# A change to a kernel

A Trainium2 kernel in raw Bass. Each change is traced through the code before it is run; then its result is given, and at the end why.

## The inputs

The reference program's inputs, by name, type and shape:

~~~text
x: float32 [16, 256, 512]
ctx_2048: float32 [16, 256, 512]
mask_BxS2_bf1: bool [16, 256]
L0_xattn_theta_w: float32 [128, 256]
L0_xattn_theta_b: float32 [128]
L0_xattn_phi_w: float32 [128, 256]
L0_xattn_phi_b: float32 [128]
L0_xattn_g_w: float32 [128, 256]
L0_xattn_g_b: float32 [128]
L0_xattn_w_w: float32 [256, 128]
L0_xattn_w_b: float32 [256]
L0_xattn_bn_gamma: float32 [256]
L0_xattn_bn_beta: float32 [256]
L0_xattn_bn_mean: float32 [256]
L0_xattn_bn_var: float32 [256]
L1_xattn_Wq: float32 [512, 512]
L1_xattn_Wk: float32 [512, 512]
L1_xattn_Wv: float32 [512, 512]
L1_xattn_Wo: float32 [512, 512]
L1_xattn_ln_gamma: float32 [512]
L1_xattn_ln_beta: float32 [512]
L1_xattn_gate: float32 [1]
~~~

## The kernel

This version passes the check below. Parts that the changes do not touch are left out, as marked.

~~~python
from contextlib import ExitStack
import concourse.bass as bass
from concourse import mybir
F32 = mybir.dt.float32
F32R = mybir.dt.float32r
U8 = mybir.dt.uint8
ALU = mybir.AluOpType
ACT = mybir.ActivationFunctionType
AX = mybir.AxisListType
P = 128
LN_EPS = 1e-5
BN_EPS = 1e-5
def two_layer_cross_attention(
    nc, x, ctx2, mask, wpgT, thT, ww, cols, pgb, wkT, wqT, wvT, woT, mask_bias, out,
):
    B, C, N = x.shape
    CI = thT.shape[1]
    H = 16
    DH = N // H
    KC = C // P
    KN = N // P
    G = H // 4
    RQ = 3 * DH
    R_MASK, R_M = RQ, RQ + 1
    R_ALL = RQ + 3
    SCALE = float(DH) ** -0.5
    assert C == 256 and N == 512 and CI == P and DH == 32
    V_THB, V_GAM, V_BET, V_MEAN, V_VAR, V_WB, V_LG, V_LB, V_GATE = 0, 1, 3, 5, 7, 9, 11, 15, 19
    NV = 20
    with ExitStack() as ctx:
        def sb(name, shape, dt=F32):
            return ctx.enter_context(nc.sbuf_tensor(name, shape, dt))
        def bank(name):
            return ctx.enter_context(nc.psum_tensor(name, [P, 512], F32))
        per = {}
        def sem(name, each_sample):
            s = ctx.enter_context(nc.semaphore(name))
            per[name] = each_sample
            return (s, name)
        def after(eng, s, sample, k):
            value = per[s[1]] * sample + k
            if isinstance(value, int) and value <= 0:
                return
            eng.wait_ge(s[0], value)
        def after_plain(eng, s, sample, k):
            if not isinstance(sample, int):
                eng.wait_ge(vec_in[0], 48)
            after(eng, s, sample, k)
# ... lines 49 to 70 left out
        pg32 = sb("pg32", [P, KN, 2 * CI])
# ... lines 72 to 77 left out
        x1 = sb("x1", [P, KC, N])
# ... lines 79 to 81 left out
        qst = sb("qst", [P, H, C], F32R)
# ... lines 83 to 102 left out
        ST = [bank("ST0"), bank("ST1")]
        PV = bank("PV")
        CB = [bank("C0"), bank("C1")]
        DB = [bank("D0"), bank("D1")]
        EB = bank("E")
        SB = [(DB + ST)[n % 4] if n < 10 else ST[n % 2] for n in range(H)]
# ... lines 109 to 112 left out
        ident_set = sem("ident_set", 0)
        qst_set = sem("qst_set", 0)
        mask_done = sem("mask_done", 0)
        setup_v = sem("setup_v", 0)
        setup_bn = sem("setup_bn", 0)
        setup_g = sem("setup_g", 0)
        gate_done = sem("gate_done", 0)
        w_high = sem("w_high", 0)
        w_low = sem("w_low", 0)
        wk_low = sem("wk_low", 0)
        small_high = sem("small_high", 0)
        small_low = sem("small_low", 0)
        ww_scaled = sem("ww_scaled", 0)
        wwT_full = sem("wwT_full", 0)
        wwT_done = sem("wwT_done", 0)
        bias_stored = sem("bias_stored", 0)
        HALF_IN = (2 * 5 + 1) * 16
# ... lines 130 to 134 left out
        pg_full, th_full, aT_full = sem("pg_full", 2), sem("th_full", 1), sem("aT_full", 2)
# ... lines 136 to 139 left out
        pg32_done, pgH_done, pgL_done = sem("pg32_done", 2), sem("pgH_done", 2), sem("pgL_done", 2)
# ... lines 141 to 146 left out
        QH_done, QL_done = sem("QH_done", 2), sem("QL_done", 2)
        V_done = sem("V_done", 2)
        max_done, mH_done, mL_done = sem("max_done", H), sem("mH_done", 2), sem("mL_done", 2)
        pts_done = sem("pts_done", H)
        exp_done, rec_done, o32_done = sem("exp_done", H), sem("rec_done", G), sem("o32_done", G)
        oH_done, oL_done, out_done = sem("oH_done", 2), sem("oL_done", 2), sem("out_done", 2)
        res_done = sem("res_done", 1)
        st6_done, mv_done, ve_done, rstd_done, xhat_done = (
            sem("st6_done", 2), sem("mv_done", 5), sem("ve_done", 1), sem("rstd_done", 1), sem("xhat_done", 2))
        nmean_done, shift_done = sem("nmean_done", 1), sem("shift_done", 1)
        xH_done, xL_done = sem("xH_done", 1), sem("xL_done", 1)
        cH_done, cL_done = sem("cH_done", 1), sem("cL_done", 1)
        small = pg32[:, :, :].rearrange("p a b -> p (a b)")
        s_wpg = small[:, 0:512].rearrange("p (k n) -> p k n", k=KC)
        s_th = small[:, 512:768].rearrange("p (k n) -> p k n", k=KC)
        s_ww = small[:, 768:1024].rearrange("p (k n) -> p k n", k=KC)
        stage = [
            [(0, KN, pt[:, 0:4, :])],
            [(0, KN, pt[:, 4:8, :])],
            [(0, 2, res[:, :, :]), (2, KN, pts[:, :, :].rearrange("p (k a) c -> p k (a c)", k=2))],
            [(0, KN, pt[:, 0:4, :])],
        ]
        CUT = [sum(len(stage[m]) for m in range(n + 1)) for n in range(4)]
        big = [(wk, wkT), (wq, wqT), (wv, wvT), (wo, woT)]
        STN = [8 * (k // 8) + 2 * (k % 4) + (k % 8) // 4 for k in range(H)]
        block = ctx.enter_context(nc.Block())
        @block.sync
        def _(sp):
            def load_c(s):
                after_plain(sp, aT_full, s, 0)
                sp.dma_start(cin[:, :, :], ctx2[s].rearrange("(k p) n -> p k n", p=P)).then_inc(c_in[0], 16)
            def load_x(s):
                after_plain(sp, x1_done, s, 0)
                after_plain(sp, xL_done, s, 0)
                sp.dma_start(xin[:, :, :], x[s].rearrange("(k p) n -> p k n", p=P)).then_inc(x_in[0], 16)
            def low_rows(s, half, dst, low, row, done):
                after_plain(sp, done, s, half + 1)
                d = dst[:, :, :].rearrange("p (f j g) t -> p f j g t", f=2, j=4)
                for j in range(4):
                    sp.dma_start(d[row:row + DH, half, j, :, :].bitcast(F32),
                                 low[DH * j:DH * j + DH, 2 * half:2 * half + 2, :].bitcast(F32)
                                 ).then_inc(half_in[half][0], 16)
            def high_again(s, half, dst, row, moved):
                after_plain(sp, moved[half], s, 4)
                sp.dma_start(dst[row:row + DH, 8 * half:8 * half + 8, :].bitcast(F32),
                             dst[0:DH, 8 * half:8 * half + 8, :].bitcast(F32)).then_inc(half_in[half][0], 16)
            def stack_k(s, half):
                after_plain(sp, ST_full, s, 8 * half - 8)
                if isinstance(s, int) and s == 0 and half == 0:
                    sp.wait_ge(bias_stored[0], 16)
                    sp.wait_ge(stack_set[0], 1)
                sp.dma_start(kst[R_MASK:R_MASK + 1, 8 * half:8 * half + 8, :].bitcast(F32),
                             mask_bias[s].rearrange("(o n) -> o n", o=1).unsqueeze(1).to_broadcast([1, 8, C])
                             ).then_inc(half_in[half][0], 16)
                low_rows(s, half, kst, ks[:, 1, :, :], 2 * DH, KL_done)
                high_again(s, half, kst, DH, k_moved)
            def stack_q(s, half):
                low_rows(s, half, qst, qs[:, 1, :, :], DH, QL_done)
                high_again(s, half, qst, 2 * DH, q_moved)
            def load_weight(n):
                for k0, k1, place in stage[n]:
                    sp.dma_start(place, big[n][1][k0 * P:k1 * P, :].rearrange("(k p) n -> p k n", p=P)
                                 ).then_inc(stage_in[n][0], 16)
            load_c(0)
            sp.dma_start(small[:, 0:512], wpgT.rearrange("(k p) n -> p k n", p=P)).then_inc(stage_in[4][0], 16)
            load_x(0)
            sp.dma_start(vec[:, :], cols).then_inc(vec_in[0], 16)
# ... lines 214 to 218 left out
                load_weight(n)
            sp.wait_ge(setup_v[0], 1)
            sp.dma_start(mask_bias, mask_row[:, :].bitcast(F32)).then_inc(bias_stored[0], 16)
            load_c(1)
            sp.wait_ge(w_high[0], 1)
            sp.wait_ge(wk_low[0], 1)
            load_weight(3)
            def turn(cb, nb, pb):
                if pb is not None and cb is not None:
                    load_c(pb)
                if nb is not None:
                    stack_k(nb, 0)
                    if pb is not None:
                        load_x(pb)
                    stack_q(nb, 0)
                    stack_k(nb, 1)
                    stack_q(nb, 1)
                    for half in range(2):
                        for a, s in enumerate((mH_done, mL_done)):
                            after_plain(sp, s, nb, half + 1)
                            sp.dma_start(qst[R_M + a:R_M + a + 1, 8 * half:8 * half + 8, :].bitcast(F32),
                                         mrow[:, a, :].bitcast(F32)).then_inc(mrow_in[0], 16)
                if cb is not None:
                    after_plain(sp, out_done, cb, 2)
                    sp.dma_start(out[cb].rearrange("(k p) n -> p k n", p=P), res[:, :, :]).then_inc(stored[0], 16)
            turn(None, 0, 1)
            turn(0, 1, 2)
            with sp.Fori(1, B - 2) as i:
# ... lines 247 to 251 left out
        def _(pool):
            pool.memset(ident[:, :], 0.0).then_inc(ident_set[0], 1)
            pool.memset(ones[:, :], 1.0).then_inc(const_done[0], 1)
            pool.memset(neg_half[:, :], -0.5).then_inc(const_done[0], 1)
            pool.wait_ge(ident_set[0], 1)
            pool.affine_select(out=ident[:, :], in_=ident[:, :], compare_op=ALU.not_equal, fill=1.0,
                               base=0, pattern=[[-1, P]], channel_multiplier=1).then_inc(const_done[0], 1)
            def make_rstd(s):
                after(pool, ve_done, s, 1)
                pool.tensor_tensor(rstd[:, :], var_eps[:, :], neg_half[:, :], ALU.pow).then_inc(rstd_done[0], 1)
                after(pool, rstd_done, s, 1)
                after(pool, nmean_done, s, 1)
                pool.tensor_tensor(nshift[:, :], nmean[:, :], rstd[:, :], ALU.mult).then_inc(shift_done[0], 1)
            def x_low(s):
                after(pool, xH_done, s, 1)
                pool.tensor_tensor(xs[:, 1, :], xin[:, :, :].rearrange("p k n -> p (k n)"),
                                   xs[:, 0, :].bitcast(F32), ALU.subtract).then_inc(xL_done[0], 1)
            def c_low(s):
                after(pool, cH_done, s, 1)
                pool.tensor_tensor(cs[:, 1, :], cin[:, :, :].rearrange("p k n -> p (k n)"),
                                   cs[:, 0, :].bitcast(F32), ALU.subtract).then_inc(cL_done[0], 1)
            pool.wait_ge(const_done[0], 3)
            pool.memset(kst[RQ:P, :, :].bitcast(F32), -1.0).then_inc(stack_set[0], 1)
            pool.wait_ge(stack_set[0], 1)
            make_rstd(0)
            x_low(0)
            pool.wait_ge(setup_bn[0], 1)
            pool.tensor_tensor(bn_tmp[:, :], bn_scale[:, :], neg_half[:, :], ALU.pow).then_inc(setup_g[0], 1)
            def phi_g_low(s):
                for i in range(2):
                    after(pool, pgH_done, s, i + 1)
                    src = pg32[:, 2 * i:2 * i + 2, :].rearrange("p m (w c) -> p m w c", w=2)
                    pool.tensor_tensor(gpv[:, 2 * i:2 * i + 2, :, 1, :], src,
                                       gpv[:, 2 * i:2 * i + 2, :, 0, :].bitcast(F32),
                                       ALU.subtract).then_inc(pgL_done[0], 1)
            def cut_low(n):
                pool.wait_ge(w_high[0], CUT[n])
                w = big[n][0]
                for k0, k1, place in stage[n]:
                    pool.tensor_tensor(w[:, 1, k0:k1, :], place, w[:, 0, k0:k1, :].bitcast(F32),
                                       ALU.subtract).then_inc(w_low[0], 1)
            phi_g_low(0)
            def turn(cb, nb, pb):
                def out_low(i):
                    after(pool, oH_done, cb, i + 1)
                    pool.tensor_tensor(os_[:, 1, 2 * i:2 * i + 2, :], o32[:, 2 * i:2 * i + 2, :],
                                       os_[:, 0, 2 * i:2 * i + 2, :].bitcast(F32),
                                       ALU.subtract).then_inc(oL_done[0], 1)
                if cb is None:
                    for n in range(1, 4):
                        cut_low(n)
                else:
                    for k in range(H if nb is not None else 0):
                        after(pool, exp_done, cb, k + 1)
                        if k % 4 == 0:
                            after(pool, PV_full, cb, k // 4)
                        pool.tensor_tensor(pts[:, k % 4, :], pt[:, k % 8, 0:C], pt[:, k % 8, C:2 * C],
                                           ALU.add).then_inc(pts_done[0], 1)
                        if k == 11:
                            out_low(0)
                    if nb is None:
                        out_low(0)
                    out_low(1)
                if pb is not None:
                    make_rstd(pb)
                    c_low(pb)
                    x_low(pb)
                    phi_g_low(pb)
# ... lines 320 to 326 left out
        def _(act):
            def x_high(s):
                after(act, x_in, s, 16)
                after(act, Q_full, s, 0)
                act.activation(xs[:, 0, :], xin[:, :, :].rearrange("p k n -> p (k n)"), ACT.Copy).then_inc(xH_done[0], 1)
            def c_high(s):
                after(act, c_in, s, 16)
                after(act, V_full, s, 0)
                act.activation(cs[:, 0, :], cin[:, :, :].rearrange("p k n -> p (k n)"), ACT.Copy).then_inc(cH_done[0], 1)
            def normalise(s):
                after(act, cH_done, s, 1)
                after(act, cL_done, s, 1)
                after(act, rstd_done, s, 1)
                after(act, shift_done, s, 1)
                for k in range(KC):
                    act.activation(cin[:, k, :], cin[:, k, :], ACT.Identity, bias=nshift[:, k:k + 1],
                                   scale=rstd[:, k:k + 1]).then_inc(xhat_done[0], 1)
            def theta_high(s):
                after(act, th_full, s, 1)
                act.activation(ths[:, 0, :], CB[0][:, :], ACT.Identity,
                               bias=vec[:, V_THB:V_THB + 1]).then_inc(thH_done[0], 1)
            def a_transposed_out(s, cb):
                after(act, aL_done, s, 0)
                if cb is not None:
                    after(act, oL_done, cb, 2)
                for d in range(KN):
                    if d % 2 == 0:
                        after(act, aT_full, s, d // 2 + 1)
                    act.activation(a32[:, d, :], DB[d // 2][:, (d % 2) * C:(d % 2) * C + C], ACT.Identity,
                                   bias=vec[:, V_LB + d:V_LB + d + 1],
                                   scale=vec[:, V_LG + d:V_LG + d + 1]).then_inc(a32_done[0], 1)
                    if d % 2:
                        after(act, a32_done, s, d + 1)
                        after(act, pg_full, s, 2)
                        act.activation(aT[:, 0, d - 1:d + 1, :], a32[:, d - 1:d + 1, :], ACT.Copy
                                       ).then_inc(aH_done[0], 1)
            def cut_high(n):
                act.wait_ge(stage_in[n][0], 16 * len(stage[n]))
                for k0, k1, place in stage[n]:
                    act.activation(big[n][0][:, 0, k0:k1, :], place, ACT.Copy).then_inc(w_high[0], 1)
            c_high(0)
            x_high(0)
            act.wait_ge(vec_in[0], 48)
            act.activation(gate_t[:, :], vec[:, V_GATE:V_GATE + 1], ACT.Tanh).then_inc(gate_done[0], 1)
            normalise(0)
            cut_high(0)
            a_transposed_out(0, None)
            theta_high(0)
            def turn(cb, nb, pb):
                TB = ST if nb is not None else ST + DB
                def exp(k):
                    if cb is None:
                        return
                    if k % 4 == 0:
                        after(act, PV_full, cb, max(k // 4 - 1, 0))
                    if k == 0 and isinstance(cb, int) and cb == 0:
                        act.wait_ge(w_low[0], CUT[3] - 1)
                    after(act, ST_full, cb, k + 1)
                    act.activation(pt[:, k % 8, :], TB[k % len(TB)][:, :], ACT.Exp, scale=SCALE).then_inc(exp_done[0], 1)
                def keep_x1():
                    after(act, stored, cb, 0)
                    after(act, x1_done, cb, 2)
                    act.activation(res[:, :, :], x1[:, :, :], ACT.Copy).then_inc(res_done[0], 1)
                def high(full, bank_, dst, i, done, free, free_k):
                    after(act, free, nb, free_k)
                    after(act, full, nb, i + 1)
                    act.activation(dst[:, 0, 2 * i:2 * i + 2, :], bank_[:, :].rearrange("p (a t) -> p a t", a=2),
                                   ACT.Copy).then_inc(done[0], 1)
                k_high = lambda i: high(K_full, DB[i], ks, i, KH_done, pre_full, 0)
                q_high = lambda i: high(Q_full, DB[i], qs, i, QH_done, M_full, 1)
                x1T_high = lambda i: high(x1T_full, CB[i], x1T, i, x1TH_done, th_full, 1)
                def move(dst, src, half, j, done, moved):
                    after(act, ST_full, nb, 8 * half - 8)
                    after(act, done, nb, half + 1)
                    n = 8 * half + 2 * j
                    act.activation(dst[0:DH, n:n + 2, :], src[DH * j:DH * j + DH, 0, 2 * half:2 * half + 2, :].bitcast(F32),
                                   ACT.Copy).then_inc(moved[half][0], 1)
                k_move = lambda half, j: move(kst, ks, half, j, KH_done, k_moved)
                q_move = lambda half, j: move(qst, qs, half, j, QH_done, q_moved)
                def values(i):
                    if cb is not None:
                        after(act, PV_full, cb, 4)
                    after(act, V_full, nb, i + 1)
                    act.activation(vt[:, i, :], CB[i][:, :], ACT.Copy).then_inc(V_done[0], 1)
                S1, S2 = nb is not None, cb is not None
                exp(0)
                exp(1)
                if S1:
                    if cb is None:
                        cut_high(1)
                        cut_high(2)
                exp(2)
                exp(3)
                if S1:
                    k_high(0)
                if S2 and S1:
                    keep_x1()
                for k in range(4, 8):
                    exp(k)
                if S1:
                    k_high(1)
                    x1T_high(0)
                    x1T_high(1)
                for k in range(8, 12):
                    exp(k)
                    if S1:
                        k_move(0, k - 8)
                if S1:
                    q_high(0)
                    q_move(0, 0)
                    q_move(0, 1)
                exp(12)
                if S1:
                    q_move(0, 2)
                    q_move(0, 3)
                exp(13)
                exp(14)
                exp(15)
                if S1:
                    q_high(1)
                    for j in range(4):
                        k_move(1, j)
                    for j in range(4):
                        q_move(1, j)
                    if cb is None:
                        cut_high(3)
                    values(0)
                if pb is not None:
                    c_high(pb)
                if S1:
                    values(1)
                if pb is not None:
                    x_high(pb)
                    normalise(pb)
                    a_transposed_out(pb, cb)
                    theta_high(pb)
            turn(None, 0, 1)
            turn(0, 1, 2)
            with act.Fori(1, B - 2) as i:
                turn(i, i + 1, i + 2)
# ... lines 467 to 469 left out
        def _(dve):
            def stats(s):
                after(dve, c_in, s, 16)
                for k in range(KC):
                    dve.bn_stats(st6[:, k, :], cin[:, k, :]).then_inc(st6_done[0], 1)
                after(dve, st6_done, s, KC)
                dve.tensor_tensor(mv[:, :, 0], st6[:, :, 1], st6[:, :, 4], ALU.add).then_inc(mv_done[0], 1)
                dve.tensor_tensor(mv[:, :, 1], st6[:, :, 1], st6[:, :, 4], ALU.subtract).then_inc(mv_done[0], 1)
                dve.tensor_tensor(ve[:, :], st6[:, :, 2], st6[:, :, 5], ALU.add).then_inc(mv_done[0], 1)
                after(dve, mv_done, s, 3)
                dve.tensor_scalar(nmean[:, :], mv[:, :, 0], -0.5, None, ALU.mult).then_inc(nmean_done[0], 1)
                dve.tensor_scalar(ve2[:, :], ve[:, :], 1.0 / N, LN_EPS, ALU.mult, ALU.add).then_inc(mv_done[0], 1)
                dve.scalar_tensor_tensor(out=dsq[:, :], in0=mv[:, :, 1], scalar=0.25, in1=mv[:, :, 1],
                                         op0=ALU.mult, op1=ALU.mult).then_inc(mv_done[0], 1)
                after(dve, mv_done, s, 5)
                dve.tensor_tensor(var_eps[:, :], ve2[:, :], dsq[:, :], ALU.add).then_inc(ve_done[0], 1)
            def theta_low(s):
                after(dve, thH_done, s, 1)
                dve.scalar_tensor_tensor(out=ths[:, 1, :], in0=CB[0][:, :], scalar=vec[:, V_THB:V_THB + 1],
                                         in1=ths[:, 0, :].bitcast(F32), op0=ALU.add,
                                         op1=ALU.subtract).then_inc(thL_done[0], 1)
            def phi_g_high(s, i):
                after(dve, pgL_done, s, 0)
                after(dve, pg_full, s, i + 1)
                dve.tensor_tensor(pg32[:, 2 * i:2 * i + 2, :], CB[i][:, :].rearrange("p (m n) -> p m n", m=2),
                                  bias_pg[:, :].unsqueeze(1).to_broadcast([P, 2, 2 * CI]), ALU.add
                                  ).then_inc(pg32_done[0], 1)
                after(dve, pg32_done, s, i + 1)
                dve.tensor_copy(gpv[:, 2 * i:2 * i + 2, :, 0, :],
                                pg32[:, 2 * i:2 * i + 2, :].rearrange("p m (w c) -> p m w c", w=2)
                                ).then_inc(pgH_done[0], 1)
            def a_low(s):
                for i in range(2):
                    after(dve, aH_done, s, i + 1)
                    dve.tensor_tensor(aT[:, 1, 2 * i:2 * i + 2, :], a32[:, 2 * i:2 * i + 2, :],
                                      aT[:, 0, 2 * i:2 * i + 2, :].bitcast(F32), ALU.subtract).then_inc(aL_done[0], 1)
            dve.memset(qst[RQ:P, :, :].bitcast(F32), 1.0).then_inc(qst_set[0], 1)
            stats(0)
            dve.wait_ge(stage_in[4][0], 16)
            dve.tensor_copy(wpg[:, 0, :, :], s_wpg).then_inc(small_high[0], 1)
            dve.wait_ge(small_high[0], 1)
            dve.tensor_tensor(wpg[:, 1, :, :], s_wpg, wpg[:, 0, :, :].bitcast(F32), ALU.subtract).then_inc(small_low[0], 1)
            after(dve, cH_done, 0, 1)
            dve.tensor_tensor(cs[:, 1, :], cin[:, :, :].rearrange("p k n -> p (k n)"),
                              cs[:, 0, :].bitcast(F32), ALU.subtract).then_inc(cL_done[0], 1)
            dve.wait_ge(vec_in[0], 48)
            dve.tensor_scalar(bn_scale[:, :], vec[:, V_VAR:V_VAR + KC], BN_EPS, None, ALU.add).then_inc(setup_bn[0], 1)
            dve.tensor_scalar(rec[0:B, :], mask8[:, :], 1.0, 3e38, ALU.subtract, ALU.mult).then_inc(mask_done[0], 1)
            dve.wait_ge(mask_done[0], 1)
# ... lines 519 to 521 left out
            dve.wait_ge(small_high[0], 2)
            dve.tensor_tensor(thw[:, 1, :, :], s_th, thw[:, 0, :, :].bitcast(F32), ALU.subtract).then_inc(small_low[0], 1)
            dve.wait_ge(setup_g[0], 1)
            dve.tensor_tensor(bn_scale[:, :], bn_tmp[:, :], vec[:, V_GAM:V_GAM + KC], ALU.mult).then_inc(setup_bn[0], 1)
            dve.tensor_tensor(bn_shift[:, :], vec[:, V_WB:V_WB + KC], vec[:, V_MEAN:V_MEAN + KC],
                              ALU.subtract).then_inc(setup_bn[0], 1)
            dve.wait_ge(setup_bn[0], 3)
            dve.tensor_tensor(bn_tmp[:, :], bn_shift[:, :], bn_scale[:, :], ALU.mult).then_inc(setup_bn[0], 1)
            for k in range(KC):
                dve.tensor_scalar(s_ww[:, k, :], s_ww[:, k, :], bn_scale[:, k:k + 1], None,
                                  ALU.mult).then_inc(ww_scaled[0], 1)
            dve.wait_ge(setup_bn[0], 4)
            dve.tensor_tensor(bn_shift[:, :], bn_tmp[:, :], vec[:, V_BET:V_BET + KC], ALU.add).then_inc(setup_bn[0], 1)
            dve.wait_ge(wwT_full[0], 1)
            dve.tensor_copy(wwT[:, 0, :], EB[:, 0:C]).then_inc(wwT_done[0], 1)
            dve.wait_ge(wwT_done[0], 1)
            dve.tensor_tensor(wwT[:, 1, :], EB[:, 0:C], wwT[:, 0, :].bitcast(F32), ALU.subtract).then_inc(wwT_done[0], 1)
            phi_g_high(0, 0)
            phi_g_high(0, 1)
            dve.wait_ge(w_high[0], 1)
            dve.tensor_tensor(wk[:, 1, :, :], stage[0][0][2], wk[:, 0, :, :].bitcast(F32), ALU.subtract).then_inc(wk_low[0], 1)
            a_low(0)
            theta_low(0)
            dve.wait_ge(gate_done[0], 1)
            def turn(cb, nb, pb):
                def low(done_h, bank_, dst, hi, i, s, done):
                    after(dve, done_h, s, i + 1)
                    dve.tensor_tensor(dst, bank_[:, :].rearrange("p (a t) -> p a t", a=2), hi.bitcast(F32),
                                      ALU.subtract).then_inc(done[0], 1)
                AB = [PV] if nb is not None else [PV, EB]
                def attended(g):
                    if cb is None:
                        return
                    if g == 0:
                        if nb is not None:
# ... lines 557 to 570 left out
                if nb is not None:
# ... lines 572 to 584 left out
                    dve.tensor_tensor(as_[:, 1, :], EB[:, 0:C], as_[:, 0, :].bitcast(F32),
                                      ALU.subtract).then_inc(AL_done[0], 1)
                k_low = lambda i: low(KH_done, DB[i], ks[:, 1, 2 * i:2 * i + 2, :], ks[:, 0, 2 * i:2 * i + 2, :],
                                      i, nb, KL_done)
                q_low = lambda i: low(QH_done, DB[i], qs[:, 1, 2 * i:2 * i + 2, :], qs[:, 0, 2 * i:2 * i + 2, :],
                                      i, nb, QL_done)
                x1T_low = lambda i: low(x1TH_done, CB[i], x1T[:, 1, 2 * i:2 * i + 2, :],
                                        x1T[:, 0, 2 * i:2 * i + 2, :], i, nb, x1TL_done)
                def sum_x1():
                    if cb is not None:
                        after(dve, res_done, cb, 1)
                    for i in range(KC):
                        after(dve, wy_full, nb, i + 1)
                        dve.scalar_tensor_tensor(out=x1[:, i, :], in0=CB[i][:, :], scalar=bn_shift[:, i:i + 1],
                                                 in1=xin[:, i, :], op0=ALU.add, op1=ALU.add).then_inc(x1_done[0], 1)
                def maximum(n):
                    after(dve, pre_full, nb, n + 1)
                    dve.tensor_reduce(mx[:, :, n], SB[n][:, :].rearrange("p (a s) -> p a s", a=2),
                                      AX.X, ALU.max).then_inc(max_done[0], 1)
                def maxima_rows(half):
                    after(dve, mT_full, nb, half + 1)
                    after(dve, mrow_in, nb, 32 * half)
                    dve.tensor_copy(mrow[:, 0, :], PV[0:H // 2, 0:C]).then_inc(mH_done[0], 1)
                    after(dve, mH_done, nb, half + 1)
                    dve.tensor_tensor(mrow[:, 1, :], PV[0:H // 2, 0:C], mrow[:, 0, :].bitcast(F32),
                                      ALU.subtract).then_inc(mL_done[0], 1)
                OB = [EB, EB] if nb is not None else CB
                def final(i):
                    after(dve, O_full, cb, i + 1)
                    if nb is not None:
                        after(dve, res_done, cb, 1)
                    else:
                        after(dve, stored, cb, 0)
                    dve.scalar_tensor_tensor(out=res[:, i, :], in0=OB[i][:, :], scalar=gate_t[:, 0:1],
                                             in1=(x1 if nb is None else res)[:, i, :], op0=ALU.mult, op1=ALU.add).then_inc(out_done[0], 1)
                S1, S2 = nb is not None, cb is not None
                if S1:
                    k_low(0)
                if S2:
                    attended(0)
                if S1:
                    sum_x1()
                    k_low(1)
                    x1T_low(0)
                    x1T_low(1)
                if S2:
                    attended(1)
                if S1:
                    q_low(0)
                if pb is not None:
                    stats(pb)
                if S2:
                    attended(2)
                if S1:
                    q_low(1)
                if S2:
                    attended(3)
                if S1:
                    for n in range(10):
                        maximum(n)
                if S2:
                    final(0)
                if S1:
                    maximum(10)
                    maxima_rows(0)
                    maximum(11)
                    maximum(12)
                if pb is not None:
                    phi_g_high(pb, 0)
                if S1:
                    maximum(13)
                if pb is not None:
                    phi_g_high(pb, 1)
                if S1:
                    maximum(14)
                    maximum(15)
                if pb is not None:
                    a_low(pb)
                if S1:
                    maxima_rows(1)
# ... lines 665 to 675 left out
        def _(pe):
            PASSES = ((0, 0), (0, 1), (1, 0))
            def product(dst, depth, left, right, only=None):
                jobs = [(k, a, b) for k in range(depth) for a, b in PASSES]
                last = None
                for n, (k, a, b) in enumerate(jobs):
                    if only is None or n in only:
                        last = pe.matmul(dst, left(a, k), right(b, k), start=(n == 0), stop=(n == len(jobs) - 1))
                return last
            def a_transposed(s_, nb):
                after(pe, xhat_done, s_, 2)
                for d in range(KN):
                    if d % 2 == 0 and nb is not None:
                        after(pe, max_done, nb, 9 + d // 2)
                    for s in range(KC):
                        last = pe.transpose(DB[d // 2][:, (d % 2) * C + s * P:(d % 2) * C + (s + 1) * P],
                                            cin[:, s, d * P:(d + 1) * P], ident[:, :])
                    if d % 2:
                        last.then_inc(aT_full[0], 1)
            def phi_g(s, i, nb):
                after(pe, cH_done, s, 1)
                after(pe, cL_done, s, 1)
                if nb is not None:
                    after(pe, V_done, nb, i + 1)
                for m in (2 * i, 2 * i + 1):
                    last = product(CB[i][:, (m % 2) * 256:(m % 2) * 256 + 256], KC,
                                   lambda a, k: ck[:, a, k, m * P:(m + 1) * P], lambda b, k: wpg[:, b, k, :])
                last.then_inc(pg_full[0], 1)
            def theta(s):
                after(pe, xH_done, s, 1)
                after(pe, xL_done, s, 1)
                after(pe, pg32_done, s, 1)
                product(CB[0][:, :], KC, lambda a, k: thw[:, a, k, :], lambda b, k: xk[:, b, k, :]
                        ).then_inc(th_full[0], 1)
            pe.wait_ge(small_low[0], 1)
            phi_g(0, 0, None)
            phi_g(0, 1, None)
            pe.wait_ge(const_done[0], 3)
            pe.wait_ge(ww_scaled[0], 2)
            for k in range(KC):
                last = pe.transpose(EB[:, k * P:(k + 1) * P], s_ww[:, k, :], ident[:, :])
            last.then_inc(wwT_full[0], 1)
            a_transposed(0, None)
            pe.wait_ge(small_low[0], 2)
            theta(0)
            def turn(cb, nb, pb):
                def m_product():
                    after(pe, pgL_done, nb, 2)
                    if cb is not None:
                        after(pe, mL_done, cb, 2)
                    for m in range(KN):
                        for a in range(2):
                            last = pe.matmul(PV[:, 0:2 * P], gpv[:, m, 1, a, :],
                                             gpv[:, m, 0, :, :].rearrange("p a c -> p (a c)"),
                                             start=(m == 0 and a == 0), stop=(m == KN - 1 and a == 1))
                    last.then_inc(M_full[0], 1)
                def a_product():
                    after(pe, ML_done, nb, 1)
                    if cb is not None:
                        after(pe, out_done, cb, 0)
                    else:
                        pe.wait_ge(wwT_done[0], 2)
                    product(EB[:, 0:C], 1, lambda a, k: ms[:, a, :], lambda b, k: wwT[:, b, :]).then_inc(A_full[0], 1)
                def w_y():
                    after(pe, AL_done, nb, 1)
                    after(pe, thL_done, nb, 1)
                    for i in range(KC):
                        product(CB[i][:, :], 1, lambda a, k: as_[:, a, i * P:(i + 1) * P],
                                lambda b, k: ths[:, b, :]).then_inc(wy_full[0], 1)
                def x1_transposed():
                    after(pe, x1_done, nb, 2)
                    for d in range(KN):
                        for s in range(KC):
                            last = pe.transpose(CB[d // 2][:, (d % 2) * C + s * P:(d % 2) * C + (s + 1) * P],
                                                x1[:, s, d * P:(d + 1) * P], ident[:, :])
                        if d % 2:
                            last.then_inc(x1T_full[0], 1)
                def k_tile(g):
                    if g == 0:
                        pe.wait_ge(wk_low[0], 1) if isinstance(nb, int) and nb == 0 else None
                        after(pe, aL_done, nb, 2)
                    last = product(DB[g // 2][:, (g % 2) * C:(g % 2) * C + C], KN,
                                   lambda a, k: wk[:, a, k, g * P:(g + 1) * P], lambda b, k: aT[:, b, k, :])
                    if g % 2:
                        last.then_inc(K_full[0], 1)
                def q_tile(g):
                    if g == 0:
                        pe.wait_ge(w_low[0], CUT[1] - 1) if isinstance(nb, int) and nb == 0 else None
                        after(pe, x1TL_done, nb, 2)
                    if g % 2 == 0:
                        after(pe, KL_done, nb, g // 2 + 1)
                    last = product(DB[g // 2][:, (g % 2) * C:(g % 2) * C + C], KN,
                                   lambda a, k: wq[:, a, k, g * P:(g + 1) * P], lambda b, k: x1T[:, b, k, :])
                    if g % 2:
                        last.then_inc(Q_full[0], 1)
                def scores(n):
                    if n == 0:
                        if isinstance(nb, int) and nb == 0:
                            pe.wait_ge(qst_set[0], 1)
                    if n % 8 == 0:
                        after(pe, half_in[n // 8], nb, HALF_IN)
                    if n < 2:
                        after(pe, QL_done, nb, n + 1)
                    elif n >= 4:
                        after(pe, max_done, nb, n - 3 if n < 12 else n - 1)
                    elif cb is not None:
                        after(pe, exp_done, cb, 13 + n)
                    for t in range(2):
                        last = pe.matmul(SB[n][:, t * C:(t + 1) * C], qst[0:R_MASK + 1, n, t * P:(t + 1) * P],
                                         kst[0:R_MASK + 1, n, :], start=True, stop=True)
                    last.then_inc(pre_full[0], 1)
                def maxima_transposed(half):
                    after(pe, max_done, nb, 8 * half + 8)
                    if half == 1:
                        after(pe, mL_done, nb, 1)
                    elif cb is not None:
                        after(pe, o32_done, cb, G)
                    else:
                        after(pe, m32_done, nb, 2)
                    for t in range(2):
                        last = pe.transpose(PV[0:H // 2, t * P:(t + 1) * P], mx[:, t, 8 * half:8 * half + 8], ident[:, :])
                    last.then_inc(mT_full[0], 1)
                TB = ST if nb is not None else ST + DB
                AB = [PV] if nb is not None else [PV, EB]
                def scores_t(k):
                    if cb is None:
                        return
                    if k % 8 == 0:
                        after(pe, mrow_in, cb, 32 * (k // 8 + 1))
                    if k < 2:
                        after(pe, max_done, cb, 15 + k)
                    elif k >= len(TB):
                        after(pe, exp_done, cb, k - len(TB) + 1)
                    n = STN[k]
                    for s in range(2):
                        last = pe.matmul(TB[k % len(TB)][:, s * C:(s + 1) * C], kst[0:R_ALL, n, s * P:(s + 1) * P],
                                         qst[0:R_ALL, n, :], start=True, stop=True)
                    last.then_inc(ST_full[0], 1)
                def attend(g):
                    if cb is None:
                        return
                    if g == 0:
                        after(pe, V_done, cb, 2)
                        after(pe, mL_done, cb, 2)
                        if nb is not None:
                            after(pe, m32_done, nb, 2)
                    after(pe, exp_done, cb, 4 * g + 4)
                    if g >= len(AB):
                        after(pe, o32_done, cb, g - len(AB) + 1)
                    elif g == 1:
                        after(pe, out_done, cb, 0)
                    dst = AB[g % len(AB)]
                    for s in range(2):
                        for j in range(4):
                            h = 4 * g + j
                            pe.matmul(dst[DH * j:DH * j + DH, 0:C], vt[:, s, DH * h:DH * h + DH],
                                      pt[:, (g % 2) * 4 + j, s * C:(s + 1) * C], start=(s == 0), stop=(s == 1))
                    if nb is None:
                        for s in range(2):
                            for j in range(4):
                                last = pe.matmul(dst[DH * j:DH * j + DH, C:2 * C], ones[:, :],
                                                 pt[:, (g % 2) * 4 + j, s * C:(s + 1) * C], start=(s == 0), stop=(s == 1))
                    else:
                        after(pe, pts_done, cb, 4 * g + 4)
                        for j in range(4):
                            last = pe.matmul(dst[DH * j:DH * j + DH, C:2 * C], ones[:, :], pts[:, j, :],
                                             start=True, stop=True)
                    last.then_inc(PV_full[0], 1)
                def v_matmuls(lo, hi):
                    for q in range(lo, hi):
                        i, w = divmod(q, 12)
                        last = product(CB[i][:, :], KN, lambda a, k: aT[:, a, k, i * P:(i + 1) * P],
                                       lambda b, k: wv[:, b, k, :], only=(w,))
                        if w == 11:
                            last.then_inc(V_full[0], 1)
                def o_matmuls(lo, hi):
                    for q in range(lo, hi):
                        i, w = divmod(q, 12)
                        if w == 0:
                            if isinstance(cb, int) and cb == 0:
                                pe.wait_ge(w_low[0], CUT[3] - 1)
                            if nb is not None and i == 0:
                                after(pe, AL_done, nb, 1)
                            elif nb is not None:
                                after(pe, out_done, cb, 1)
                        if w % 6 == 0:
                            after(pe, oL_done, cb, w // 6 + 1)
                        last = product((CB[i] if nb is None else EB)[:, :], KN, lambda a, k: os_[:, a, k, i * P:(i + 1) * P],
                                       lambda b, k: wo[:, b, k, :], only=(w,))
                        if w == 11:
                            last.then_inc(O_full[0], 1)
                S1, S2 = nb is not None, cb is not None
                beside = {k: [] for k in range(-1, H)}
                if S1:
                    beside[1] = [m_product, lambda: k_tile(0)]
                    beside[3] = [a_product, lambda: k_tile(1)]
                    beside[5] = [w_y]
                    beside[6] = [lambda: k_tile(2)]
                    beside[7] = [lambda: k_tile(3)]
                    beside[8] = [x1_transposed]
                    beside[10] = [lambda: q_tile(0)]
                    beside[11] = [lambda: q_tile(1)]
                    beside[12] = [lambda: q_tile(2)]
                    beside[14] = [lambda: q_tile(3)]
                if S2:
                    for g in range(G - 1):
                        beside[4 * g + 5].insert(0, lambda g=g: attend(g))
                for k in range(-1, H):
                    if k >= 0:
                        scores_t(k)
                    for job in beside[k]:
                        job()
                if S1:
                    pe.wait_ge(w_low[0], CUT[2] - 1) if isinstance(nb, int) and nb == 0 else None
                    v_matmuls(0, 3 if S2 else 24)
                if S2:
                    attend(G - 1)
                V_AT = {0: (3, 6), 1: (6, 10), 2: (10, 13), 3: (13, 17), 4: (17, 19), 5: (19, 21), 6: (21, 24)}
                O_AT = {n: (3 * n - 21, 3 * n - 18) for n in range(7, 11)}
                for n in range(H):
                    if S1:
                        scores(n)
                        if S2 and n in V_AT:
                            v_matmuls(*V_AT[n])
                        if n == 10:
                            maxima_transposed(0)
                    if S1 and S2 and n in O_AT:
                        o_matmuls(*O_AT[n])
                    if pb is not None:
                        if n in (11, 12):
                            phi_g(pb, n - 11, nb)
                        if n == 13:
                            a_transposed(pb, nb)
                        if n == 14:
                            theta(pb)
                if S1 and S2:
                    o_matmuls(12, 18)
                if S1:
                    maxima_transposed(1)
                if S1 and S2:
                    o_matmuls(18, 24)
                if not S1:
                    for part in range(2):
                        for i in range(2):
                            o_matmuls(12 * i + 6 * part, 12 * i + 6 * part + 6)
            turn(None, 0, 1)
            turn(0, 1, 2)
            with pe.Fori(1, B - 2) as i:
                turn(i, i + 1, i + 2)
            turn(B - 2, B - 1, None)
            turn(B - 1, None, None)
def kernel(**inputs):
# ... lines 928 to 931 left out
    def by_partition(name):
        return a[name].reshape(-1, 128).T
# ... lines 934 to 953 left out
    args = [nc.dram_tensor(k, v.shape, mybir.dt.from_np(v.dtype), kind="ExternalInput").ap()
            for k, v in arrays.items()]
    B, C, N = a["x"].shape
    args.append(nc.dram_tensor("mask_bias", (B, C), F32, kind="Internal").ap())
    args.append(nc.dram_tensor("out", (B, C, N), F32, kind="ExternalOutput").ap())
# ... lines 959 to 962 left out
~~~

## The check

Each version is built for the chip and then run in the instruction-level simulator with its race detector on. The run must end, and the outputs must be finite and agree with the reference within bounds. A version can fail by a data race, a semaphore race, a deadlock, NaN or inf, wrong values, a read of memory that it has not written, or a refusal by the build. The simulator fills memory that was never written with NaN and refuses most reads of bytes that still belong to an earlier tile.

## Change 1, to the kernel above

~~~diff
--- before.py
+++ after.py
@@ -228,10 +228,13 @@
                     load_c(pb)
                 if nb is not None:
                     stack_k(nb, 0)
+                    if cb is None:
+                        stack_k(nb, 1)
                     if pb is not None:
                         load_x(pb)
                     stack_q(nb, 0)
-                    stack_k(nb, 1)
+                    if cb is not None:
+                        stack_k(nb, 1)
                     stack_q(nb, 1)
                     for half in range(2):
                         for a, s in enumerate((mH_done, mL_done)):
@@ -277,6 +280,9 @@
             x_low(0)
             pool.wait_ge(setup_bn[0], 1)
             pool.tensor_tensor(bn_tmp[:, :], bn_scale[:, :], neg_half[:, :], ALU.pow).then_inc(setup_g[0], 1)
+            pool.wait_ge(setup_g[0], 1)
+            pool.memset(qst[RQ:P, :, :].bitcast(F32), 1.0).then_inc(qst_set[0], 1)
+            pool.wait_ge(qst_set[0], 1)
             def phi_g_low(s):
                 for i in range(2):
                     after(pool, pgH_done, s, i + 1)
@@ -370,8 +376,8 @@
             act.activation(gate_t[:, :], vec[:, V_GATE:V_GATE + 1], ACT.Tanh).then_inc(gate_done[0], 1)
             normalise(0)
             cut_high(0)
+            theta_high(0)
             a_transposed_out(0, None)
-            theta_high(0)
             def turn(cb, nb, pb):
                 TB = ST if nb is not None else ST + DB
                 def exp(k):
@@ -413,8 +419,8 @@
                 exp(1)
                 if S1:
                     if cb is None:
-                        cut_high(1)
-                        cut_high(2)
+                        for n in range(1, 4):
+                            cut_high(n)
                 exp(2)
                 exp(3)
                 if S1:
@@ -432,6 +438,9 @@
                     if S1:
                         k_move(0, k - 8)
                 if S1:
+                    if cb is None:
+                        for j in range(4):
+                            k_move(1, j)
                     q_high(0)
                     q_move(0, 0)
                     q_move(0, 1)
@@ -444,14 +453,15 @@
                 exp(15)
                 if S1:
                     q_high(1)
-                    for j in range(4):
+                    for j in range(4 if cb is not None else 0):
                         k_move(1, j)
                     for j in range(4):
                         q_move(1, j)
-                    if cb is None:
-                        cut_high(3)
+                if pb is not None and cb is None:
+                    c_high(pb)
+                if S1:
                     values(0)
-                if pb is not None:
+                if pb is not None and cb is not None:
                     c_high(pb)
                 if S1:
                     values(1)
@@ -503,7 +513,6 @@
                     after(dve, aH_done, s, i + 1)
                     dve.tensor_tensor(aT[:, 1, 2 * i:2 * i + 2, :], a32[:, 2 * i:2 * i + 2, :],
                                       aT[:, 0, 2 * i:2 * i + 2, :].bitcast(F32), ALU.subtract).then_inc(aL_done[0], 1)
-            dve.memset(qst[RQ:P, :, :].bitcast(F32), 1.0).then_inc(qst_set[0], 1)
             stats(0)
             dve.wait_ge(stage_in[4][0], 16)
             dve.tensor_copy(wpg[:, 0, :, :], s_wpg).then_inc(small_high[0], 1)
@@ -532,16 +541,15 @@
                                   ALU.mult).then_inc(ww_scaled[0], 1)
             dve.wait_ge(setup_bn[0], 4)
             dve.tensor_tensor(bn_shift[:, :], bn_tmp[:, :], vec[:, V_BET:V_BET + KC], ALU.add).then_inc(setup_bn[0], 1)
+            phi_g_high(0, 0)
+            phi_g_high(0, 1)
             dve.wait_ge(wwT_full[0], 1)
             dve.tensor_copy(wwT[:, 0, :], EB[:, 0:C]).then_inc(wwT_done[0], 1)
             dve.wait_ge(wwT_done[0], 1)
             dve.tensor_tensor(wwT[:, 1, :], EB[:, 0:C], wwT[:, 0, :].bitcast(F32), ALU.subtract).then_inc(wwT_done[0], 1)
-            phi_g_high(0, 0)
-            phi_g_high(0, 1)
+            theta_low(0)
             dve.wait_ge(w_high[0], 1)
             dve.tensor_tensor(wk[:, 1, :, :], stage[0][0][2], wk[:, 0, :, :].bitcast(F32), ALU.subtract).then_inc(wk_low[0], 1)
-            a_low(0)
-            theta_low(0)
             dve.wait_ge(gate_done[0], 1)
             def turn(cb, nb, pb):
                 def low(done_h, bank_, dst, hi, i, s, done):
@@ -618,6 +626,8 @@
                     dve.scalar_tensor_tensor(out=res[:, i, :], in0=OB[i][:, :], scalar=gate_t[:, 0:1],
                                              in1=(x1 if nb is None else res)[:, i, :], op0=ALU.mult, op1=ALU.add).then_inc(out_done[0], 1)
                 S1, S2 = nb is not None, cb is not None
+                if cb is None:
+                    a_low(nb)
                 if S1:
                     k_low(0)
                 if S2:
@@ -710,14 +720,14 @@
             pe.wait_ge(small_low[0], 1)
             phi_g(0, 0, None)
             phi_g(0, 1, None)
+            pe.wait_ge(small_low[0], 2)
+            theta(0)
             pe.wait_ge(const_done[0], 3)
             pe.wait_ge(ww_scaled[0], 2)
             for k in range(KC):
                 last = pe.transpose(EB[:, k * P:(k + 1) * P], s_ww[:, k, :], ident[:, :])
             last.then_inc(wwT_full[0], 1)
             a_transposed(0, None)
-            pe.wait_ge(small_low[0], 2)
-            theta(0)
             def turn(cb, nb, pb):
                 def m_product():
                     after(pe, pgL_done, nb, 2)
@@ -869,6 +879,9 @@
                 if S1:
                     beside[1] = [m_product, lambda: k_tile(0)]
                     beside[3] = [a_product, lambda: k_tile(1)]
+                    if cb is None:
+                        beside[1] = [m_product, a_product]
+                        beside[3] = [lambda: k_tile(0), lambda: k_tile(1)]
                     beside[5] = [w_y]
                     beside[6] = [lambda: k_tile(2)]
                     beside[7] = [lambda: k_tile(3)]
@@ -879,7 +892,7 @@
                     beside[14] = [lambda: q_tile(3)]
                 if S2:
                     for g in range(G - 1):
-                        beside[4 * g + 5].insert(0, lambda g=g: attend(g))
+                        beside[4 * g + (5 if S1 else 7)].insert(0, lambda g=g: attend(g))
                 for k in range(-1, H):
                     if k >= 0:
                         scores_t(k)
@@ -887,11 +900,11 @@
                         job()
                 if S1:
                     pe.wait_ge(w_low[0], CUT[2] - 1) if isinstance(nb, int) and nb == 0 else None
-                    v_matmuls(0, 3 if S2 else 24)
+                    v_matmuls(0, 4 if S2 else 24)
                 if S2:
                     attend(G - 1)
-                V_AT = {0: (3, 6), 1: (6, 10), 2: (10, 13), 3: (13, 17), 4: (17, 19), 5: (19, 21), 6: (21, 24)}
-                O_AT = {n: (3 * n - 21, 3 * n - 18) for n in range(7, 11)}
+                V_AT = {0: (4, 6), 1: (6, 10), 2: (10, 13), 3: (13, 17), 4: (17, 19), 5: (19, 21), 6: (21, 24)}
+                O_AT = {n: (3 * n - 18, 3 * n - 15) for n in range(6, 10)}
                 for n in range(H):
                     if S1:
                         scores(n)
@@ -908,11 +921,13 @@
                             a_transposed(pb, nb)
                         if n == 14:
                             theta(pb)
-                if S1 and S2:
+                    elif S1 and S2 and 11 <= n < 15:
+                        o_matmuls(3 * n - 21, 3 * n - 18)
+                if pb is not None and S2:
                     o_matmuls(12, 18)
                 if S1:
                     maxima_transposed(1)
-                if S1 and S2:
+                if pb is not None and S2:
                     o_matmuls(18, 24)
                 if not S1:
                     for part in range(2):
~~~

### Trace

1. The diff, hunk by hunk.
- Sync `turn`: for `cb is None`, `stack_k(nb, 1)` moves ahead of `load_x` and `stack_q(nb, 0)`; touches `kst`, `half_in[1]`, `k_moved[1]`.
- Pool: gains `memset(qst[RQ:P])` with `qst_set`; DVE loses the same memset.
- Act prologue: `theta_high(0)` before `a_transposed_out(0, None)`.
- Act `turn`, `cb is None`: `cut_high(3)`, `k_move(1, j)` and `c_high(pb)` move earlier.
- DVE prologue: `phi_g_high(0, 0)` and `(0, 1)` before the `wwT_full` wait; `theta_low(0)` before `wk_low`; `a_low` moves into `turn`. Touches `pg32`, CB, EB, `wwT`, `aT`.
- PE prologue: `theta(0)` before the `s_ww` transposes and `a_transposed(0)`.
- PE `turn`: `a_product` and `k_tile(0)` reordered for `cb is None`; `attend` at `4g+7` without `nb`; `v_matmuls`/`o_matmuls` split differently.

2. Sync. Does the early `stack_k(0, 1)` hang? `ST_full` value 8*1-8 = 0 is skipped. It needs `KL_done` 2 and `k_moved[1]` 4. Act's `k_move(1, j)` now comes before `q_high(0)` and needs only `KH_done` 2, which follows from `k_high(1)`. Nothing there needs `load_x(1)` or `stack_q`. The count per half stays 6 + 5 = 11 DMAs, 176, equal to `HALF_IN`. Closed.

3. `qst` memset on Pool. Rows 96..127 start on a partition that Pool already uses for `kst[RQ:P]`. The first reader, `scores(0)`, has `pe.wait_ge(qst_set[0], 1)`. The `mrow` DMAs into rows 97 and 98 wait `mH_done`/`mL_done`, downstream of those scores. The other `qst` writers touch rows 0..95. The new `setup_g` wait needs Pool's own previous instruction, which needs `setup_bn` 1 from DVE, early. Closed.

4. Prologue waits: is there a cycle? PE runs `phi_g(0,0)`, `phi_g(0,1)`, then `theta(0)` waiting `xH_done` 1, `xL_done` 1, `pg32_done` 1. Pool's `x_low(0)` depends on `stats(0)` and Act's `x_high(0)`. `pg32_done` 1 comes from DVE's `phi_g_high(0, 0)`, which now precedes the `wwT_full` wait, so PE proceeds. `wwT_full` then needs only `const_done` 3 and `ww_scaled` 2, already issued by DVE. DVE's `theta_low(0)` needs `thH_done`, which Act gives after `normalise(0)` and `cut_high(0)`; neither needs anything later from DVE. `a_transposed(0)` comes later on PE and only feeds Act's next call. No cycle.

5. `phi_g_high(0, 1)` and the bytes it writes. `small = pg32[:, :, :].rearrange("p a b -> p (a b)")` spans 4*256 = 1024 columns. `s_ww = small[:, 768:1024]`, so `s_ww` is exactly `pg32[:, 3, :]`. For i = 1 the write is `pg32[:, 2:4, :]`, columns 512..1023: it covers `s_th` (512..767) and all of `s_ww`.
The reader of the scaled `s_ww` is PE: `pe.transpose(EB[:, k * P:(k + 1) * P], s_ww[:, k, :], ident[:, :])`, k = 0, 1. Before the change DVE held the write behind `dve.wait_ge(wwT_full[0], 1)`, which PE raises after the last of those transposes. Now the write stands before that wait. What still orders the two?

6. Test in both directions. The DVE write waits `pgL_done` 0 (skipped) and `pg_full` 2. PE raises `pg_full` 2 at the end of `phi_g(0, 1)`, before `theta(0)` and before the transposes, so the write does not wait for the reads. The reads wait `small_low` 2, `xH_done`, `xL_done`, `pg32_done` 1, `const_done` 3 and `ww_scaled` 2. `pg32_done` 1 is the i = 0 write only; `ww_scaled` 2 and `small_low` 2 are raised earlier on DVE. Nothing makes the reads wait for the i = 1 write. The Trainium skill's architecture page says the engines are independent processors, synchronised only through semaphores. So the i = 1 write and both transposes have no order either way.

7. Effect on values: with `theta(0)` ahead of them, the transposes are likely to see phi/g values in place of the scaled weight, making `wwT` wrong as well. The missing order exists on every schedule, however.
The i = 0 write is different: columns 0..511 are `s_wpg`, whose printed readers on DVE ended with `small_low` 1, raised before PE's `phi_g` could start. `s_th` is read by DVE's low part earlier, after `small_high` 2, which signals its high part; DVE's later wait for `setup_bn` 3, raised by a DVE instruction behind both reads, covers them before the i = 1 write. Those close.

8. Remaining PSUM banks. `theta(0)` writes CB[0] after `pg32_done` 1, the only read of CB[0] by `phi_g_high`. `theta_low` reads CB[0] after `thH_done`; `w_y` waits `thL_done`. For EB, the `wwT` reads end with `wwT_done` 2, on which `a_product` waits. Closed.

9. Act `turn`. `cut_high(3)` waits `stage_in[3]`; sync's `load_weight(3)` waits `w_high` 1 and `wk_low` 1, both prologue work, and `load_c(1)` waits `aT_full` 2, also prologue. `c_high(1)` waits `V_full` 2; with `cb` None PE runs `v_matmuls(0, 24)` without needing `V_done`. No hang.

10. PE `turn`. `attend(0)` at k = 7, `attend(1)` at 11, `attend(2)` at 15: `exp(8)` needs `PV_full` 1 and `exp(12)` needs 2, while `scores_t(7)` needs only `exp_done` 4 and `scores_t(11)` only 8. No cycle. `O_AT` covers 0..12 at n = 6..9; the tail covers 12..24 at n = 11..14, waiting `out_done` 1 from `final(0)`, which needs maxima 0..9 and `O_full` 1, all issued. The DVE lines inside `turn` and `attended` are partly left out; the finding does not rest on them.

11. Weighing. No build refusal or hang was found in the printed lines. The certain fault is the unordered pair on `pg32[:, 3, :]`: DVE's `phi_g_high(0, 1)` write against PE's `s_ww` transposes. Wrong values may follow, but the race detector is expected to meet the missing order first. The forecast is a data race in SBUF in the prologue.

Verdict before the run: it fails with a data race (chance of passing: 3 in 100).

### Result

The version failed with a data race.

~~~text
RaceCondition: Single-core race (core 0)
WRITE(pg32) without proper synchronization with prior op READ(pg32) which is PE instruction #31, but this WRITE is only synchronized with PE instructions through #24.
Prior Instruction I-1881 :  PE Matmult wait:S[ww_scaled]>=2 out=[dt.float32@E_set:[[512, 128], [1, 128]]] in=[dt.float32@ident_set:[[128, 128], [1, 128]], dt.float32@pg32_set+768:[[1024, 128], [1, 128]]] start_tensor_calc=True stop_tensor_calc=True is_transpose=True tile_size=(128, 128) tile_position=(0, 0) 
Current Instruction I-1244 : DVE TensorTensor wait:S[pg_full]>=2 out=[dt.float32@pg32_set+512:[[1024, 128], [1, 512]]] in=[dt.float32@C1_set:[[512, 128], [1, 512]], dt.float32@bias_pg_set:[[256, 128], [0, 2], [1, 256]]] op=AluOpType.add  update:S[pg32_done]++1
~~~

## Trying a fix

Steps 5 and 6 found this fault. The message's WRITE is `phi_g_high(0, 1)`, from `pg32` column 512, after `pg_full` 2; its READ, PE #31 at column 768, is an `s_ww` transpose. Moving just that call behind the existing `wwT_full` wait orders them; `phi_g_high(0, 0)` stays early.

~~~diff
--- before.py
+++ after.py
@@ -543,6 +543,6 @@
             dve.tensor_tensor(bn_shift[:, :], bn_tmp[:, :], vec[:, V_BET:V_BET + KC], ALU.add).then_inc(setup_bn[0], 1)
             phi_g_high(0, 0)
+            dve.wait_ge(wwT_full[0], 1)
             phi_g_high(0, 1)
-            dve.wait_ge(wwT_full[0], 1)
             dve.tensor_copy(wwT[:, 0, :], EB[:, 0:C]).then_inc(wwT_done[0], 1)
             dve.wait_ge(wwT_done[0], 1)
~~~

`wwT_full` rises with PE's last `s_ww` transpose, so the write follows both reads. No cycle appears: `theta(0)`, ahead of those transposes, needs only `pg32_done` 1, which the early `phi_g_high(0, 0)` gives. The CB[1] read still precedes `theta_low(0)`, and so `w_y`. The main risk is a second fault in the reordered turns or left-out lines; none shows in the printed waits, so passing is likely. Chance of passing: 87 in 100.

The patched version passed the check.

The run confirms that the moved call removes the race and that the printed waits form no hang; the patched version was not run on a chip. The patch cures the fault and gives up part of one early move: `phi_g_high(0, 1)` again waits `wwT_full` 1, though it still stands ahead of the two `wwT` writes. The forecast's "needs only `pg32_done` 1" is too narrow: `theta(0)` also waits `small_low` 2, `xH_done` 1 and `xL_done` 1. No run tested the other hunks alone.

## Why change 1 failed

A buffer used for staging may be overwritten only where some chain of waits, direct or through other engines, puts the write after every read of the old bytes on other engines. Before the change, DVE's place behind `dve.wait_ge(wwT_full[0], 1)` gave that order, although the wait stands there for the reads of EB. It protected `s_ww` without naming it.

On a chip the values could come out wrong: the Trainium skill's architecture page says engines synchronise only through semaphores, and a write that lands before the reads gives the transposes phi/g values in place of weights.

The trace in hindsight. Steps 5 and 6 decided it: they named the columns, the lost wait and the two one-sided waits.

Step 10's count for `O_AT` holds: `(3 * n - 18, 3 * n - 15)` gives 0 to 3 at n = 6 and 9 to 12 at n = 9. Its tail at n = 11 to 14 runs only where `pb` is None; with `pb`, the two calls after the loop do 12 to 24.

Step 4 has two slips that do not change its conclusion. `const_done` 3 is raised by Pool, not by DVE. `a_transposed(0)` does not only feed Act's next call, since sync's `load_c(1)` waits `aT_full` 2, as step 9 itself says.

The failing run stopped at the missing order, so step 7's wrong values were never shown. That steps 2, 3, 4, 9 and 10 found no hang fits the patched version's pass. Step 10 noted the left-out `attended` lines and did not rest on them.

To carry over. When work is moved ahead of a wait, check whether its output buffer also serves, under another name, as staging that a different engine still reads, and whether the moved-past wait was what ordered that read.
